# A change to a kernel

A Trainium2 kernel in raw Bass. Each change is traced through the code before it is run; then its result is given, and at the end why.

## The inputs

From the reference program:

~~~python
kernel_name = 'mk_conv_seq_d4_conv_nchw128_e1eb27'
~~~

The reference program's inputs, by name, type and shape:

~~~text
x: float32 [4, 128, 64, 64]
L0_conv_q_w: float32 [128, 128]
L0_conv_q_b: float32 [128]
L0_conv_v_w: float32 [128, 128]
L0_conv_v_b: float32 [128]
L0_conv_lw1_w: float32 [32, 128]
L0_conv_lw1_b: float32 [32]
L0_conv_lw2_w: float32 [1, 32]
L0_conv_lw2_b: float32 [1]
L0_conv_bw1_w: float32 [32, 128]
L0_conv_bw1_b: float32 [32]
L0_conv_bw2_w: float32 [1, 32]
L0_conv_bw2_b: float32 [1]
L0_conv_lin_w: float32 [128, 128, 3, 3]
L0_conv_lin_b: float32 [128]
L1_conv_W_in: float32 [128, 256]
L1_conv_K_conv: float32 [128, 1, 3, 3]
L1_conv_b_conv: float32 [128]
L1_conv_gamma: float32 [128]
L1_conv_beta: float32 [128]
L1_conv_W_dt: float32 [128, 136]
L1_conv_b_dt: float32 [136]
L1_conv_W_dtr: float32 [8, 128]
L1_conv_b_dtr: float32 [128]
L1_conv_A_log: float32 [128, 64]
L1_conv_D_param: float32 [128]
L1_conv_W_out: float32 [128, 128]
L2_conv_Wf: float32 [1, 128]
L2_conv_bf: float32 [1]
L2_conv_Wg: float32 [1, 128]
L2_conv_bg: float32 [1]
L2_conv_Wh: float32 [128, 128]
L2_conv_bh: float32 [128]
L3_conv_Win: float32 [512, 128]
L3_conv_conv_w: float32 [256, 1, 4]
L3_conv_conv_b: float32 [256]
L3_conv_Wx: float32 [40, 256]
L3_conv_Wdt: float32 [256, 8]
L3_conv_bdt: float32 [256]
L3_conv_A_log: float32 [256, 16]
L3_conv_D: float32 [256]
L3_conv_Wout: float32 [128, 256]
L3_conv_gn_w: float32 [128]
L3_conv_gn_b: float32 [128]
~~~

## The kernel

This version passes the check below. Parts that the changes do not touch are left out, as marked.

~~~python
from contextlib import ExitStack
import numpy as _np
import concourse.bass as bass
from concourse import mybir
F32 = mybir.dt.float32
BF16 = mybir.dt.bfloat16
ALU = mybir.AluOpType
ACT = mybir.ActivationFunctionType
AX = mybir.AxisListType
B, C, H, W = 4, 128, 64, 64
N = H * W
T = N // 128
BANK = 512
# ... lines 14 to 16 left out
    at, out = 0, {}
# ... lines 18 to 21 left out
MID = C // 4
# ... lines 23 to 25 left out
def sparse_attention_layer(nc, x, w, weights_in, first_in, rest_in):
    CH = 1024
# ... lines 28 to 37 left out
    with ctx:
        sb = lambda name, shape, dt=F32: ctx.enter_context(nc.sbuf_tensor("l0_" + name, shape, dt))
        sem = lambda name: ctx.enter_context(nc.semaphore("l0_" + name))
        wt = lambda name: w[:, L0_AT[name]]
        ident, ones = wt("ident"), wt("ones")
# ... lines 43 to 66 left out
        ps = ctx.enter_context(nc.psum_tensor("l0_ps", [128, 8, BANK], F32))
# ... lines 68 to 92 left out
        def _(pe):
# ... lines 94 to 99 left out
            with pe.Fori(0, B) as b:
# ... lines 101 to 126 left out
                for t in range(T):
                    p, at = t // 4 % 2, t // 8 * BANK + t % 4 * 128
                    own = slice(2 * MID * p, 2 * MID * (p + 1))
# ... lines 130 to 202 left out
        def _(act):
# ... lines 204 to 207 left out
            with act.Fori(0, B) as b:
# ... lines 209 to 220 left out
                def step(new, old, older, h):
# ... lines 222 to 231 left out
                    def copy(g):
                        act.wait_ge([even_mm, odd_mm][g % 2], (b * T + old) * (G // 2) + g // 2 + 1 + TURNED_CREDIT)
                        act.wait_ge(av_mm, (b * T + old) * G + g - 1 + AV_CREDIT)
                        nc.scalar.activation(attnT[:, g % 2, :], ps[:, 4 + g % 2, :],
                                             ACT.Copy).then_inc([even_out, odd_out][g % 2], 1)
# ... lines 237 to 242 left out
                    def out():
                        act.wait_ge(av_mm, (b * T + older) * G + G + AV_CREDIT)
                        nc.scalar.activation(y[:, ds(older * 2 + 1, 2), 1:W + 1],
                                             ps[:, 6 + h, 0:128].rearrange("p (a c) -> p a c", a=2),
                                             ACT.Copy).then_inc(o_out, 1)
# ... lines 248 to 379 left out
PARTS = 3
SEL = 32
# ... lines 382 to 386 left out
def scan_layer(nc, x, w, sel, weights_in, conv_weights):
    CH = 1024
    NC = N // CH
    NCH = B * NC
    PAIRS = S1 // 2
    BLK = CH // 128
    HS, DS, CS, XS = 4, 4, 5, 4
    ctx = ExitStack()
    with ctx:
        sb = lambda name, shape, dt=F32: ctx.enter_context(nc.sbuf_tensor("l1_" + name, shape, dt))
        sem = lambda name: ctx.enter_context(nc.semaphore("l1_" + name))
        wt = lambda name: w[:, L1_AT[name]]
        ident = wt("ident")
        half = lambda j: slice(j * BANK, (j + 1) * BANK)
# ... lines 401 to 403 left out
        hc = sb("hc", [128, CS, CH])
        decay = sb("decay", [128, DS, CH])
        xt = sb("xt", [128, XS, BANK])
        u = sb("u", [128, 2, CH])
        delta = sb("delta", [128, 2, CH])
        du = sb("du", [128, 2, CH])
        duT = sb("duT", [128, 2, BLK, 128])
# ... lines 411 to 427 left out
        ps = ctx.enter_context(nc.psum_tensor("l1_ps", [128, 8, BANK], F32))
        flat = lambda a: ps[:, a:a + 2, :].rearrange("p a b -> p (a b)")
        even_in, odd_in, y_sum = flat(0), flat(2), flat(4)
# ... lines 431 to 442 left out
        delta_ready = sem("delta_ready"); du_ready = sem("du_ready"); duT_mm = sem("duT_mm"); duT_out = sem("duT_out")
        conv_mm = sem("conv_mm"); silu_out = sem("silu_out"); g_out = sem("g_out")
        b_mm = sem("b_mm"); inp_done = sem("inp_done"); xt_ready = sem("xt_ready"); xt_mm = sem("xt_mm")
        decay_ready = sem("decay_ready"); scan_done = sem("scan_done"); kept = sem("kept")
        c_in = [sem(f"c_in_{i}") for i in range(CS)]
        hc_done = sem("hc_done"); sum_mm = sem("sum_mm"); y_out = sem("y_out"); yg_ready = sem("yg_ready")
        out_mm = sem("out_mm"); residual_done = sem("residual_done")
        def at_least(engine, signal, count):
            if count > 0:
                engine.wait_ge(signal, count)
# ... lines 453 to 458 left out
        def _(sp):
# ... lines 460 to 462 left out
            def load_row(K, q):
# ... lines 464 to 467 left out
                sp.dma_start(hc[:, unit % CS, :], rows_dram[unit:unit + 1, :].broadcast_to([128, CH]))\
                    .then_inc(c_in[unit % CS], 16)
# ... lines 470 to 477 left out
        def _(pe):
# ... lines 479 to 508 left out
            def prep_c(K, p, j):
# ... lines 510 to 513 left out
                nc.tensor.matmul(prep_ps[0:S1, :], wt("c_w"), u[:, p, half(j)], start=True, stop=True).then_inc(bc_mm, 1)
# ... lines 515 to 529 left out
            def prep_duT(K, p, j):
# ... lines 531 to 534 left out
                else:
                    pe.wait_ge(duT_out, 2 * K + 1)
# ... lines 537 to 555 left out
            def project(K, j):
# ... lines 557 to 561 left out
                elif K + 2 == NCH:
                    pe.wait_ge(duT_out, 2 * NCH)
                else:
                    pe.wait_ge(residual_done, 2 * K)
                nc.tensor.matmul(prep_ps, wt("out_w"), yg[:, half(j)], start=True, stop=True).then_inc(out_mm, 1)
            def broadcast_B(P, p):
                k = P % PAIRS
                if k == 0:
                    pe.wait_ge(stack_ready, P // PAIRS + 1)
# ... lines 571 to 583 left out
            def add_state(unit):
                K, q = divmod(unit, S1)
                if q == 0:
                    at_least(pe, y_out, K)
                pe.wait_ge(hc_done, unit + 1)
                for j in range(2):
                    ins = nc.tensor.matmul(y_sum[:, half(j)], ident, hc[:, unit % CS, half(j)], start=q == 0,
                                           stop=q == S1 - 1)
                ins.then_inc(sum_mm, 1)
# ... lines 593 to 648 left out
        def _(act):
            def u_copy(K, p, j):
# ... lines 651 to 653 left out
                nc.scalar.activation(u[:, p, half(j)], prep_ps, ACT.Identity).then_inc(u_out, 1)
            def roots(K):
# ... lines 656 to 658 left out
                nc.scalar.activation(root[:], root[:], ACT.Exp, scale=-0.5).then_inc(root_ready, 1)
# ... lines 660 to 688 left out
            def soft_exp(K, p):
# ... lines 690 to 693 left out
                nc.scalar.activation(z1[:], z1[:], ACT.Exp, scale=-1.0).then_inc(exp_ln, 1)
# ... lines 695 to 701 left out
            def duT_copy(K, p, j):
                act.wait_ge(duT_mm, 2 * K + j + 1)
                nc.scalar.activation(duT[:, p, 4 * j:4 * j + 4, :].rearrange("p t d -> p (t d)"), prep_ps,
                                     ACT.Identity).then_inc(duT_out, 1)
            def silu(K, j):
# ... lines 707 to 709 left out
                nc.scalar.activation(cg[:, half(j)], conv_ps, ACT.Silu, bias=wt("conv_b")).then_inc(silu_out, 1)
                nc.scalar.preload_act_table_set("natural_log_exp_and_others")
            def decays(unit, p):
                K, q = divmod(unit, S1)
                if q == 0:
                    act.wait_ge(delta_ready, K + 1)
                at_least(act, scan_done, unit - DS + 1)
                nc.scalar.activation(decay[:, unit % DS, :], delta[:, p, :], ACT.Exp,
                                     scale=wt("A")[:, q:q + 1]).then_inc(decay_ready, 1)
            def odd_input(P, p):
                K, k = divmod(P, PAIRS)
                if k == 0:
                    act.wait_ge(duT_out, 2 * K + 2)
                    act.wait_ge(bt_ready, K + 1)
                for hf in range(2):
                    at_least(act, xt_mm, 2 * P + hf - XS + 1)
                    for t in range(4):
                        blk = 4 * hf + t
                        ins = nc.scalar.activation(xt[:, (2 * P + hf) % XS, t * 128:(t + 1) * 128], duT[:, p, blk, :],
# ... lines 729 to 732 left out
            nc.scalar.activation(wt("A"), wt("A"), ACT.Exp).then_inc(A_ready, 1)
# ... lines 734 to 755 left out
            for K in range(NCH):
                p = K % 2
                for k in range(PAIRS):
                    P = K * PAIRS + k
                    if P + 1 < NCH * PAIRS:
                        own = p if k + 1 < PAIRS else 1 - p
                        decays(2 * P + 2, own)
                        odd_input(P + 1, own)
                        decays(2 * P + 3, own)
# ... lines 765 to 793 left out
        def _(pool):
            def squares(K, p):
                pool.wait_ge(u_out, 2 * K + 2)
                at_least(pool, delta_ready, K)
                nc.gpsimd.tensor_tensor(usq[:], u[:, p, :], u[:, p, :], ALU.mult).then_inc(squared, 1)
            def split_rest(K):
                pool.wait_ge(part_ready, 2 * K + 1)
                own = rest[0:PARTS * SEL, :]
                nc.gpsimd.tensor_tensor(own, own, part[:], ALU.subtract).then_inc(rest_ready, 1)
# ... lines 803 to 806 left out
            def soft_max(K, p):
                pool.wait_ge(exp_ln, 3 * K + 3)
                nc.gpsimd.tensor_tensor(delta[:, p, :], delta[:, p, :], z2[:], ALU.add).then_inc(low_ready, 1)
# ... lines 810 to 812 left out
            def soft_sum(K, p):
                pool.wait_ge(low_ready, 2 * K + 2)
                nc.gpsimd.tensor_tensor(delta[:, p, :], delta[:, p, :], z3[:], ALU.add).then_inc(delta_ready, 1)
            def input_rate(K, p):
                pool.wait_ge(delta_ready, K + 1)
                pool.wait_ge(u_ready, 2 * K + 2)
                nc.gpsimd.tensor_tensor(du[:, p, :], delta[:, p, :], u[:, p, :], ALU.mult).then_inc(du_ready, 1)
            def add_conv(K):
                pool.wait_ge(g_out, 2 * K + 2)
                pool.wait_ge(y_out, K + 1)
                nc.gpsimd.tensor_tensor(yg[:], yg[:], cg[:], ALU.add).then_inc(yg_ready, 1)
            def product(unit):
                pool.wait_ge(c_in[unit % CS], 16 * (unit // CS) + 16)
                pool.wait_ge(scan_done, unit + 1)
                nc.gpsimd.tensor_tensor(hc[:, unit % CS, :], h[:, unit % HS, :], hc[:, unit % CS, :],
                                        ALU.mult).then_inc(hc_done, 1)
# ... lines 829 to 835 left out
            for K in range(NCH):
                p = K % 2
                for k in range(PAIRS):
                    P = K * PAIRS + k
# ... lines 840 to 860 left out
        def _(dve):
# ... lines 862 to 873 left out
            def scale_u(K, p, j):
                dve.wait_ge(rstd_mm, 2 * K + j + 1)
                part_u = u[:, p, half(j)]
# ... lines 877 to 883 left out
            def gate_conv(K, j):
                dve.wait_ge(silu_out, 2 * K + j + 1)
                part_g = cg[:, half(j)]
                nc.vector.scalar_tensor_tensor(out=part_g, in0=conv_ps, scalar=wt("conv_b"), in1=part_g, op0=ALU.add,
                                               op1=ALU.mult).then_inc(g_out, 1)
            def add_y(K, p):
                dve.wait_ge(sum_mm, (K + 1) * S1)
                at_least(dve, out_mm, 2 * K)
                nc.vector.scalar_tensor_tensor(out=yg[:], in0=u[:, p, :], scalar=wt("D"), in1=y_sum, op0=ALU.mult,
                                               op1=ALU.add).then_inc(y_out, 1)
            def residual(K, j):
                dve.wait_ge(out_mm, 2 * K + j + 1)
                own = x[:, K * CH + j * BANK:K * CH + (j + 1) * BANK]
                nc.vector.tensor_tensor(own, own, prep_ps, ALU.add).then_inc(residual_done, 1)
            def even_input(P, p):
                if P % PAIRS == 0:
                    dve.wait_ge(du_ready, P // PAIRS + 1)
                dve.wait_ge(b_mm, P + 1)
                nc.vector.tensor_tensor(even_in, du[:, p, :], even_in, ALU.mult).then_inc(inp_done, 1)
            def scan(P, odd):
                unit = 2 * P + odd
                K, q = divmod(unit, S1)
                if odd:
# ... lines 907 to 910 left out
                dve.wait_ge(decay_ready, unit + 1)
                at_least(dve, hc_done, unit - HS + 1)
                before = carry[:, q:q + 1] if K % NC else zero[:]
                nc.vector.tensor_tensor_scan(h[:, unit % HS, :], decay[:, unit % DS, :], odd_in if odd else even_in,
# ... lines 915 to 927 left out
            nc.vector.tensor_scalar(wt("A"), wt("A"), -1.0, None, ALU.mult).then_inc(setup, 1)
# ... lines 929 to 937 left out
            for K in range(NCH):
                p = K % 2
                for k in range(PAIRS):
                    P = K * PAIRS + k
# ... lines 942 to 945 left out
                    if P + 1 < NCH * PAIRS:
                        even_input(P + 1, p if k + 1 < PAIRS else 1 - p)
# ... lines 948 to 970 left out
def rank_one_attention_layer(nc, x, w, weights_in, x_dram):
    BANK_ORDER = [*range(1, NB), 0]
    ctx = ExitStack()
    with ctx:
        sb = lambda name, shape, dt=F32: ctx.enter_context(nc.sbuf_tensor("l2_" + name, shape, dt))
        sem = lambda name: ctx.enter_context(nc.semaphore("l2_" + name))
# ... lines 977 to 991 left out
        ps = ctx.enter_context(nc.psum_tensor("l2_ps", [128, 8, BANK], F32))
# ... lines 993 to 995 left out
        exp_ready = sem("exp_ready"); hs_ready = sem("hs_ready"); tile_mm = sem("tile_mm"); sum_mm = sem("sum_mm")
# ... lines 997 to 999 left out
        def _(sp):
            for b in range(B):
                for j in range(0, NB, 2):
                    sp.wait_ge(bank_free, NB + b * NB + j + 2)
                    at = slice(b * N + j * BANK, b * N + (j + 2) * BANK)
# ... lines 1005 to 1007 left out
        def _(pe):
            pe.sem_inc(tile_mm, 2)
            pe.wait_ge(weights_in, 16)
            with pe.Fori(0, B) as b:
# ... lines 1012 to 1022 left out
                for n, j in enumerate(BANK_ORDER):
# ... lines 1024 to 1030 left out
                def tile(t, s, start=False, stop=False):
                    pe.wait_ge(hs_ready, b * T + t + 1)
                    for j in range(NB):
                        ins = nc.tensor.matmul(ps[:, j, :], hs[:, s, :], E[:, s, j * BANK:(j + 1) * BANK], start=start,
                                               stop=stop)
                        if stop:
                            ins.then_inc(sum_mm, 1)
# ... lines 1038 to 1044 left out
                pe.wait_ge(sum_mm, b * NB + NB)
                pe.sem_inc(tile_mm, 1)
        @block.scalar
        def _(act):
            act.wait_ge(weights_in, 16)
            with act.Fori(0, B) as b:
                for n, j in enumerate(BANK_ORDER):
# ... lines 1052 to 1055 left out
                with act.Fori(0, T - 1, 2) as t:
                    for s in range(2):
                        act.wait_ge(tile_mm, b * T + t + s + 1)
                        nc.scalar.activation(E[:, s, :], g[:], ACT.Exp, scale=f[:, ds(t + s, 1)],
# ... lines 1060 to 1062 left out
        def _(dve):
            dve.sem_inc(bank_free, NB)
            dve.wait_ge(weights_in, 16)
            with dve.Fori(0, B) as b:
                nc.vector.tensor_copy(xb[:], x[:, ds(b * N, N)]).then_inc(xb_ready, 1)
                for n, j in enumerate(BANK_ORDER):
# ... lines 1069 to 1085 left out
                for n, j in enumerate(BANK_ORDER):
# ... lines 1087 to 1097 left out
                for j in range(NB):
                    dve.wait_ge(sum_mm, b * NB + j + 1)
# ... lines 1100 to 1103 left out
TI = DI // 128
S3 = 16
# ... lines 1106 to 1110 left out
C_AT = ODD_AT + S3 // 2
L3_WEIGHTS = [("u_w", DI), ("z_w", DI), ("bc_w", TI * 128), ("dtr_w", DI), ("out_w", DI), ("ident", C),
              ("A", TI * S3), ("conv_b", TI), ("dtr_b", TI), ("D", TI), ("gn_w", 1), ("gn_b", 1),
              ("group_mean", C), ("below_top", 2), ("minus_one", 1)]
L3_AT, L3_WIDTH = columns(L3_WEIGHTS)
def two_way_scan_layer(nc, x_dram, w, w3, conv3, sel, weights_in, retired, out):
    L = B * N
    CH = 1024
    NCH = L // CH
    NK = 2 * NCH
    NS = NK * TI
    PAIRS = S3 // 2
    BLK = CH // 128
    HS, DS, CS, XS = 4, 4, 5, 4
    ctx = ExitStack()
    with ctx:
        sb = lambda name, shape, dt=F32: ctx.enter_context(nc.sbuf_tensor("l3_" + name, shape, dt))
        sem = lambda name: ctx.enter_context(nc.semaphore("l3_" + name))
        rows_dram = nc.dram_tensor("l3_rows_dram", [NK * S3, CH], F32, kind="Internal").ap()
# ... lines 1130 to 1132 left out
        ident = wt("ident")
        col = lambda name, i, n=1: w[:, L3_AT[name].start + i:L3_AT[name].start + i + n]
        half = lambda j: slice(j * BANK, (j + 1) * BANK)
        taps = sb("taps", [128, K3, DI])
        ring = sb("ring", [128, (HS + DS + CS) * CH])
        slots = lambda at, n: ring[:, at * CH:(at + n) * CH].rearrange("p (s n) -> p s n", s=n)
        h, decay, hc = slots(0, HS), slots(HS, DS), slots(HS + DS, CS)
        xw = sb("xw", [128, 3, CH + PAD])
        xt = sb("xt", [128, XS, BANK])
# ... lines 1142 to 1147 stand in the diff
        stack = sb("stack", [PARTS * SEL, 2, CH], BF16)
        z1, z2, z3 = (sb(f"z{i}", [128, CH]) for i in (1, 2, 3))
        yg = sb("yg", [128, 3, CH])
        rest = sb("rest", [128, CH])
        part = sb("part", [PARTS * SEL, CH], BF16)
# ... lines 1153 to 1155 left out
        carry = sb("carry", [128, TI * S3])
# ... lines 1157 to 1159 left out
        ps = ctx.enter_context(nc.psum_tensor("l3_ps", [128, 8, BANK], F32))
        flat = lambda a: ps[:, a:a + 2, :].rearrange("p a b -> p (a b)")
        even_in, odd_in, y_sum = flat(0), flat(2), flat(4)
        odd_bank = lambda hf: ps[:, 2 + hf, :]
        U, V = ps[:, 6, :], ps[:, 7, :]
# ... lines 1165 to 1169 left out
        stack_ready = sem("stack_ready"); rows_stored = sem("rows_stored"); bt_mm = sem("bt_mm"); bt_ready = sem("bt_ready")
        delta_mm = sem("delta_mm"); delta_out = sem("delta_out"); exp_ln = sem("exp_ln")
        max_ready = sem("max_ready"); low_ready = sem("low_ready"); delta_ready = sem("delta_ready")
        du_ready = sem("du_ready"); duT_mm = sem("duT_mm"); duT_out = sem("duT_out")
# ... lines 1174 to 1179 stand in the diff
        def at_least(engine, signal, count):
            if count > 0:
                engine.wait_ge(signal, count)
        def place(K):
            d, c = divmod(K, NCH)
            return (NCH - 1 - c) * CH if d else c * CH
        forward = lambda K: K < NCH
        def keeps_before(P):
            d, i = divmod(P, NCH * TI * PAIRS)
            kept_pairs = (NCH - 1) * TI * PAIRS
# ... lines 1190 to 1194 left out
        with nc.Block() as block:
            @block.sync
            def _(sp):
# ... lines 1198 to 1206 left out
                def store_rows(K):
                    sp.wait_ge(rest_out, 2 * K + 2)
                    sp.dma_start(rows_dram[K * S3:(K + 1) * S3, :], rest[C_AT:C_AT + S3, :]).then_inc(rows_stored, 16)
                def load_c(S, q):
                    K = S // TI
                    unit = S * S3 + q
                    if q == 0 and S % TI == 0:
                        sp.wait_ge(rows_stored, 16 * K + 16)
# ... lines 1215 to 1220 stand in the diff
                    sp.dma_start(gate_dram[:, e * L + place(K):e * L + place(K) + CH], gate[:, e, :])\
                        .then_inc(gate_stored, 16)
                def load_gate(S):
                    K, e = divmod(S, TI)
# ... lines 1225 to 1234 left out
                    sp.wait_ge(recon_ready, 2 * K + 2)
                    sp.dma_start(recon_dram[:, place(K):place(K) + CH], recon[:]).then_inc(recon_stored, 16)
                sp.dma_start(w, w3).then_inc(weights_in, 16)
                sp.dma_start(conv_rows, conv3).then_inc(weights_in, 16)
# ... lines 1239 to 1244 stand in the diff
                        load_c(S, q)
                        if q == 2 and e == 1 and K + 1 < NK:
                            store_rows(K + 1)
                        if q == 3 and e == 0 and K > 1:
                            store_recon(K - 2)
                        if q == 4 and e == 0 and 3 <= K + 2 < NK:
                            load_x(K + 2)
                        if q == 6 and not forward(K):
# ... lines 1253 to 1258 stand in the diff
                load_recon(NK - 1)
                store_recon(NK - 1)
                sp.wait_ge(recon_stored, 16 * NK)
            @block.tensor
            def _(pe):
                def conv(n, some):
# ... lines 1265 to 1269 left out
                    for k in some:
                        at = j * BANK + (k if forward(K) else PAD - k)
                        ins = nc.tensor.matmul([U, V][j], taps[:, k, e * 128:(e + 1) * 128], xw[:, K % 3, at:at + BANK],
# ... lines 1273 to 1275 left out
                def project_z(S, j):
                    K, e = divmod(S, TI)
                    at = PAD + j * BANK
                    nc.tensor.matmul([V, U][j], col("z_w", e * 128, 128), xw[:, K % 3, at:at + BANK], start=True,
                                     stop=True).then_inc(z_mm, 1)
                def project_bc(K, j):
                    pe.wait_ge(u_out, 4 * K + 3 + j)
                    for e in range(TI):
                        ins = nc.tensor.matmul([U, V][j], col("bc_w", e * 128, 128), u[:, K % 2, e, half(j)],
                                               start=e == 0, stop=e == TI - 1)
                    ins.then_inc(bc_mm, 1)
                def turn_B(K):
                    pe.wait_ge(rest_out, 2 * K + 2)
                    for t in range(BLK):
                        ins = nc.tensor.transpose(V[:, t * SEL:(t + 1) * SEL], rest[DT_AT:128, t * 128:(t + 1) * 128],
                                                  w[DT_AT:128, L3_AT["ident"].start + DT_AT:L3_AT["ident"].stop])
                    ins.then_inc(bt_mm, 1)
                def project_delta(T, j):
                    e = T % TI
                    nc.tensor.matmul([V, U][j], w[DT_AT:DT_AT + R3, L3_AT["dtr_w"].start + e * 128:L3_AT["dtr_w"].start + (e + 1) * 128],
                                     rest[DT_AT:DT_AT + R3, half(j)], start=True, stop=True).then_inc(delta_mm, 1)
                def turn_du(T, j):
                    pe.wait_ge(du_ready, T + 1)
                    for t in range(4):
                        at = j * BANK + t * 128
                        ins = nc.tensor.transpose([V, U][j][:, t * 128:(t + 1) * 128], du[:, T % 2, at:at + 128], ident)
                    ins.then_inc(duT_mm, 1)
                def project_out(K, j):
                    pe.wait_ge(gated_ready, 2 * K + 2)
                    for e in range(TI):
                        ins = nc.tensor.matmul([U, V][j], col("out_w", e * 128, 128), yg[:, (K * TI + e) % 3, half(j)],
                                               start=e == 0, stop=e == TI - 1)
                    ins.then_inc(out_mm, 1)
                def broadcast_B(P):
                    S, r = divmod(P, PAIRS)
# ... lines 1311 to 1314 left out
                    for j in range(2):
                        ins = nc.tensor.matmul(even_in[:, half(j)], sel[:, r * 128:(r + 1) * 128], stack[:, K % 2, half(j)],
                                               start=True, stop=True)
                    ins.then_inc(b_mm, 1)
                def turn_back(P):
                    at_least(pe, scan_done, 2 * P)
                    for hf in range(2):
                        pe.wait_ge(xt_ready, 2 * P + hf + 1)
                        for t in range(4):
# ... lines 1324 to 1338 stand in the diff
                    more = S + 1 < NS
                    if r == 0 and more:
                        pe.wait_ge(duT_out, 2 * S + 2)
                        if e == 1:
                            pe.wait_ge(rest_out, 2 * K + 4)
# ... lines 1344 to 1387 left out
                    if r == 7 and more:
                        pe.wait_ge(duT_out, 2 * S + 3)
# ... lines 1390 to 1405 left out
                for n in (4, 5):
                    conv(n, range(K3))
                pe.wait_ge(u_out, 6)
                for j in range(2):
                    turn_du(0, j)
# ... lines 1411 to 1425 stand in the diff
            @block.scalar
            def _(act):
                def silu_u(n):
                    K, e, j = n // 4, n // 2 % 2, n % 2
                    act.wait_ge(u_mm, n + 1)
                    at_least(act, y_out, 2 * K + e - 3)
                    nc.scalar.activation(u[:, K % 2, e, half(j)], [U, V][j], ACT.Silu, bias=col("conv_b", e)).then_inc(u_out, 1)
                def silu_z(S, j):
# ... lines 1434 to 1437 left out
                    nc.scalar.activation(gate[:, e, half(j)], [V, U][j], ACT.Silu).then_inc(gate_out, 1)
                def exp_set():
                    nc.scalar.preload_act_table_set("natural_log_exp_and_others")
                def rest_copy(K, j):
# ... lines 1442 to 1446 left out
                    nc.scalar.activation(rest[:, half(j)], [U, V][j], ACT.Copy).then_inc(rest_out, 1)
# ... lines 1448 to 1455 left out
                def delta_copy(T, j):
                    act.wait_ge(delta_mm, 2 * T + j + 1)
                    nc.scalar.activation(delta[:, T % 2, half(j)], [V, U][j], ACT.Identity,
                                         bias=col("dtr_b", T % TI)).then_inc(delta_out, 1)
                def soft_exp(T):
                    act.wait_ge(delta_out, 2 * T + 2)
                    at_least(act, delta_ready, T)
                    nc.scalar.activation(z1[:], delta[:, T % 2, :], ACT.Abs)
                    act.drain()
                    nc.scalar.activation(z1[:], z1[:], ACT.Exp, scale=-1.0).then_inc(exp_ln, 1)
                def soft_log(T):
                    act.wait_ge(exp_ln, 3 * T + 1)
                    at_least(act, low_ready, T)
                    at_least(act, delta_ready, T)
                    nc.scalar.activation(z3[:], z1[:], ACT.Identity, bias=1.0)
                    act.drain()
                    nc.scalar.activation(z3[:], z3[:], ACT.Identity, bias=wt("minus_one")).then_inc(exp_ln, 1)
# ... lines 1473 to 1480 stand in the diff
                    nc.scalar.activation(recon[:, half(j)], [U, V][j], ACT.Copy).then_inc(recon_ready, 1)
                def decays(unit):
# ... lines 1483 to 1490 stand in the diff
                    K = S // TI
                    if r == 0:
                        act.wait_ge(duT_out, 2 * S + 2)
                        act.wait_ge(bt_ready, K + 1)
                    for hf in range(2):
                        at_least(act, xt_mm, 2 * P + hf - XS + 1)
                        for t in range(4):
                            ins = nc.scalar.activation(xt[:, (2 * P + hf) % XS, t * 128:(t + 1) * 128],
                                                       duT[:, S % 2, 4 * hf + t, :], ACT.Identity,
                                                       scale=BT[:, K % 2, 4 * hf + t, r:r + 1])
                        ins.then_inc(xt_ready, 1)
                def pieces(S, r):
                    K, e = divmod(S, TI)
                    n = 2 * S + 6
                    more = S + 1 < NS
                    if r == 0 and more:
                        for j in range(2):
                            delta_copy(S + 1, j)
                    if r == 1 and more:
                        soft_exp(S + 1)
                    if r == 1 and e == 1 and K + 1 < NK:
                        split_high(K + 1)
                    if r == 2 and more:
                        soft_log(S + 1)
                    if r == 3 and e == 1 and K + 1 < NK:
                        split_middle(K + 1)
                    if r == 2 and forward(K):
                        silu_u(n)
                        silu_z(S, 0)
                        exp_set()
                    if r == 4 and forward(K):
                        silu_u(n + 1)
                        silu_z(S, 1)
                        exp_set()
                    if r == 4 and not forward(K) and n < 4 * NK:
                        silu_u(n)
                        silu_u(n + 1)
                        exp_set()
                    if r == 6 and more:
                        for j in range(2):
                            duT_copy(S + 1, j)
                    if r in (5, 7) and e == 0 and K + 1 < NK:
                        rest_copy(K + 1, r // 7)
                    if r in (5, 7) and e == 1 and K and forward(K - 1):
                        result_copy(K - 1, r // 7)
                act.wait_ge(weights_in, 32)
                exp_set()
                nc.scalar.activation(wt("A"), wt("A"), ACT.Exp).then_inc(A_ready, 1)
# ... lines 1539 to 1558 left out
                for P in range(NS * PAIRS):
                    if P + 1 < NS * PAIRS:
# ... lines 1561 to 1563 left out
                    pieces(*divmod(P, PAIRS))
            @block.gpsimd
            def _(pool):
                def split_rest(K):
                    pool.wait_ge(part_ready, 2 * K + 1)
                    own = rest[0:PARTS * SEL, :]
                    nc.gpsimd.tensor_tensor(own, own, part[:], ALU.subtract).then_inc(rest_ready, 1)
# ... lines 1571 to 1577 left out
                def soft_sum(T):
                    pool.wait_ge(max_ready, T + 1)
                    pool.wait_ge(low_ready, T + 1)
                    nc.gpsimd.tensor_tensor(delta[:, T % 2, :], delta[:, T % 2, :], z3[:], ALU.add).then_inc(delta_ready, 1)
                def input_rate(T):
                    K, e = divmod(T, TI)
                    pool.wait_ge(delta_ready, T + 1)
                    pool.wait_ge(u_out, 4 * K + 2 * e + 2)
                    nc.gpsimd.tensor_tensor(du[:, T % 2, :], delta[:, T % 2, :], u[:, K % 2, e, :],
                                            ALU.mult).then_inc(du_ready, 1)
                def gating(S):
                    K, e = divmod(S, TI)
                    pool.wait_ge(y_out, S + 1)
# ... lines 1591 to 1595 left out
                def product(unit):
                    pool.wait_ge(c_in[unit % CS], 16 * (unit // CS) + 16)
                    pool.wait_ge(scan_done, unit + 1)
                    nc.gpsimd.tensor_tensor(hc[:, unit % CS, :], h[:, unit % HS, :], hc[:, unit % CS, :],
                                            ALU.mult).then_inc(hc_done, 1)
# ... lines 1601 to 1605 left out
                for P in range(NS * PAIRS):
                    S, r = divmod(P, PAIRS)
# ... lines 1608 to 1616 left out
                    if S + 1 < NS:
# ... lines 1618 to 1623 left out
                gating(NS - 1)
            @block.vector
            def _(dve):
                def bt_copy(K):
                    dve.wait_ge(bt_mm, K + 1)
                    turned = V[:, 0:BLK * SEL].rearrange("p (t n) -> p t n", t=BLK)
                    nc.vector.tensor_copy(BT[:, K % 2, :, :], turned[:, :, R3:R3 + S3 // 2]).then_inc(bt_ready, 1)
                def soft_max(T):
                    dve.wait_ge(exp_ln, 3 * T + 3)
                    own = delta[:, T % 2, :]
                    nc.vector.scalar_tensor_tensor(out=own, in0=own, scalar=0.0, in1=z2[:], op0=ALU.max,
                                                   op1=ALU.add).then_inc(max_ready, 1)
                def add_y(S):
                    K, e = divmod(S, TI)
                    dve.wait_ge(sum_mm, (S + 1) * S3)
                    if S >= 3:
                        dve.wait_ge(out_mm, 2 * ((S - 3) // TI) + 2)
                    nc.vector.scalar_tensor_tensor(out=yg[:, S % 3, :], in0=u[:, K % 2, e, :], scalar=col("D", e),
                                                   in1=y_sum, op0=ALU.mult, op1=ALU.add).then_inc(y_out, 1)
                def result(K, j):
# ... lines 1644 to 1646 left out
                    nc.vector.tensor_tensor(recon[:, half(j)], loaded[:, half(j)], [U, V][j], ALU.add).then_inc(recon_ready, 1)
                    dve.wait_ge(recon_ready, 2 * K + j + 1)
                    nc.vector.bn_stats(stats[:, place(K) // BANK + j, :], recon[:, half(j)])
                def even_input(P):
                    S, r = divmod(P, PAIRS)
# ... lines 1652 to 1655 left out
                def scan(P, odd):
                    unit = 2 * P + odd
                    S, q = divmod(unit, S3)
                    K, e = divmod(S, TI)
                    order = slice(None) if forward(K) else slice(None, None, -1)
                    if odd:
# ... lines 1662 to 1665 left out
                    dve.wait_ge(decay_ready, unit + 1)
                    at_least(dve, hc_done, unit - HS + 1)
                    before = carry[:, e * S3 + q:e * S3 + q + 1] if K % NCH else zero[:]
                    x_now = odd_in if odd else even_in
                    nc.vector.tensor_tensor_scan(h[:, unit % HS, order], decay[:, unit % DS, order], x_now[:, order],
                                                 before, ALU.mult, ALU.add).then_inc(scan_done, 1)
                def keep(unit):
                    S, q = divmod(unit, S3)
                    K, e = divmod(S, TI)
                    at = CH - 1 if forward(K) else 0
                    dve.wait_ge(scan_done, unit + 1)
                    nc.vector.tensor_copy(carry[:, e * S3 + q:e * S3 + q + 1], h[:, unit % HS, at:at + 1]).then_inc(kept, 1)
                def pieces(S, r):
                    K, e = divmod(S, TI)
                    if e == 1 and K + 1 < NK:
                        if r == 1:
                            bt_copy(K + 1)
                    if S + 1 < NS:
                        if r == 3:
                            soft_max(S + 1)
                    if r in (5, 7) and e == 1 and K and not forward(K - 1):
                        result(K - 1, r // 7)
                    if r == 3 and S == (NCH - 2) * TI:
                        dve.wait_ge(z_mm, 4 * (NCH - 3) + 4)
                        nc.vector.memset(xw[:, NCH % 3, CH:CH + PAD], 0.0).then_inc(pad_ready, 1)
# ... lines 1691 to 1697 left out
                nc.vector.tensor_scalar(wt("A"), wt("A"), -1.0, None, ALU.mult).then_inc(setup, 1)
# ... lines 1699 to 1701 left out
                for P in range(NS * PAIRS):
                    S, r = divmod(P, PAIRS)
# ... lines 1704 to 1707 left out
                    if P + 1 < NS * PAIRS:
# ... lines 1709 to 1712 left out
                    pieces(S, r)
                add_y(NS - 1)
# ... lines 1715 to 1725 left out
        with nc.Block() as block:
            @block.sync
            def _(sp):
                def load(i):
                    at = slice(i * FC, (i + 1) * FC)
# ... lines 1731 to 1791 left out
        sem = lambda name: ctx.enter_context(nc.semaphore(name))
# ... lines 1793 to 1818 left out
def packed(at, width, entries):
    w = _np.zeros((128, width), _np.float32)
# ... lines 1821 to 1824 left out
def column(a):
    return a[:, None]
def rows(a, n=128):
    return _np.broadcast_to(a[None, :], (n, a.shape[0]))
def layer0_arrays(q_w, q_b, v_w, v_b, lw1_w, lw1_b, lw2_w, lw2_b, bw1_w, bw1_b, bw2_w, bw2_b, lin_w, lin_b):
    return packed(L0_AT, L0_WIDTH, [
        ("q_w", 0, q_w.T), ("v_w", 0, v_w.T), ("branch_w1", 0, lw1_w.T), ("branch_w1", MID, bw1_w.T),
        ("branch_w2", 0, _np.concatenate([lw2_w.T, _np.zeros((MID, 1))] * 2)),
        ("branch_w2", 1, _np.concatenate([_np.zeros((MID, 1)), bw2_w.T] * 2)),
        ("lin_w", 0, lin_w.transpose(1, 2, 3, 0).reshape(C, 9 * C)), ("v_b", 0, rows(v_b)), ("q_b", 0, column(q_b)),
        ("branch_b1", 0, column(_np.concatenate([lw1_b, bw1_b] * 2))), ("branch_b2", 0, rows(lw2_b)),
        ("branch_b2", 1, rows(bw2_b)), ("lin_b", 0, column(lin_b)), ("ident", 0, _np.eye(128)),
        ("ones", 0, _np.ones((128, C)))])
def layer1_arrays(W_in, K_conv, b_conv, gamma, beta, W_dt, b_dt, W_dtr, b_dtr, A_log, D_param, W_out):
    by_unit = _np.arange(S1).reshape(2, S1 // 2).T.reshape(-1)
    even_B, odd_B, all_C = slice(R1, R1 + SEL), slice(R1 + SEL, R1 + S1), R1 + S1 + by_unit
    low_rank = _np.zeros((128, C), _np.float32)
    low_rank[DT_AT:DT_AT + R1] = W_dtr
    below_top = _np.zeros((128, 2), _np.float32)
    below_top[SEL:3 * SEL, 0] = 1
    below_top[2 * SEL:3 * SEL, 1] = 1
    entries = [("in_w", 0, W_in[:, :C]), ("bdt_w", DT_AT, W_dt[:, :R1]), ("c_w", 0, W_dt[:, all_C]),
               ("bt_w", 0, W_dt[:, odd_B]), ("bt_b", 0, rows(b_dt[odd_B])), ("dtr_w", 0, low_rank),
               ("out_w", 0, W_out), ("ident", 0, _np.eye(128)), ("ones", 0, _np.ones((128, 1))),
               ("A", 0, A_log[:, by_unit]), ("below_top", 0, below_top), ("minus_one", 0, _np.full((128, 1), -1)),
               ("bdt_b", 0, column(_np.concatenate([b_dt[even_B]] * PARTS + [b_dt[:R1]]))),
               ("c_b", 0, column(b_dt[all_C])), ("conv_b", 0, column(b_conv)), ("gamma", 0, column(gamma)),
               ("beta", 0, column(beta)), ("dtr_b", 0, column(b_dtr)), ("D", 0, column(D_param))]
    entries += [("bdt_w", a * SEL, W_dt[:, even_B]) for a in range(PARTS)]
    taps = rows(K_conv[:, 0].transpose(1, 2, 0).reshape(9 * C))
    return packed(L1_AT, L1_WIDTH, entries), _np.concatenate([W_in[:, C:], taps], 1)
def layer2_arrays(Wf, bf, Wg, bg, Wh, bh):
    return packed(L2_AT, L2_WIDTH, [("h_w", 0, Wh.T), ("f_w", 0, Wf.T), ("g_w", 0, Wg.T), ("h_b", 0, rows(bh)),
                                    ("f_b", 0, rows(bf)), ("g_b", 0, rows(bg))])
def layer3_arrays(Win, conv_w, conv_b, Wx, Wdt, bdt, A_log, D, Wout, gn_w, gn_b):
    by_unit = _np.arange(S3).reshape(2, S3 // 2).T.reshape(-1)
    B_rows, C_rows = Wx[R3:R3 + S3], Wx[R3 + S3:]
    entries = [("u_w", 0, Win[:DI].T), ("z_w", 0, Win[DI:].T), ("gn_w", 0, column(gn_w)),
               ("gn_b", 0, column(gn_b)), ("ident", 0, _np.eye(128))]
    for e in range(TI):
        own = slice(e * 128, (e + 1) * 128)
        for a in range(PARTS):
# ... lines 1867 to 1873 stand in the diff
        group_mean[first:first + GROUP, first:first + GROUP] = 1 / GROUP
    below_top = _np.zeros((128, 2), _np.float32)
    below_top[SEL:3 * SEL, 0] = 1
    below_top[2 * SEL:3 * SEL, 1] = 1
    low_rank = _np.zeros((128, DI), _np.float32)
    low_rank[DT_AT:DT_AT + R3] = Wdt.T
    entries += [("dtr_w", 0, low_rank), ("group_mean", 0, group_mean), ("below_top", 0, below_top),
                ("minus_one", 0, _np.full((128, 1), -1))]
    return packed(L3_AT, L3_WIDTH, entries), rows(conv_w[:, 0].T.reshape(K3 * DI))
def one_hot_rows():
    select = _np.zeros((PARTS * SEL, SEL, 128), _np.float32)
# ... lines 1885 to 1888 left out
def kernel(**inputs):
    import concourse.bacc as _bacc
    from concourse.bass_utils import run_bass_kernel_spmd as _run
    own = lambda layer: {k[len(layer) + 1:]: _np.asarray(v) for k, v in inputs.items() if k.startswith(layer)}
    w1, conv1 = layer1_arrays(**own("L1_conv"))
    w3, conv3 = layer3_arrays(**own("L3_conv"))
    arrays = {"x_in": _np.asarray(inputs["x"]), "w0": layer0_arrays(**own("L0_conv")), "w1": w1, "conv1": conv1,
              "w2": layer2_arrays(**own("L2_conv")), "w3": w3, "conv3": conv3, "one_hots": one_hot_rows()}
    arrays = {name: _np.ascontiguousarray(a) for name, a in arrays.items()}
# ... lines 1898 to 1904 left out
~~~

## The check

Each version is built for the chip and then run in the instruction-level simulator with its race detector on. The run must end, and the outputs must be finite and agree with the reference within bounds. A version can fail by a data race, a semaphore race, a deadlock, NaN or inf, wrong values, a read of memory that it has not written, or a refusal by the build. The simulator fills memory that was never written with NaN and refuses most reads of bytes that still belong to an earlier tile. The race detector takes semaphore waits and drains, with what follows from them, as order. Queue order serves between TensorE's matmuls and transposes, except in the row-tile case below; on another engine it does not order a compute instruction's write after an earlier compute instruction's read, whatever the distance. It also counts as data races, when nothing orders them, two engines on one PSUM bank and 32-partition quadrant, reads included; two matmuls from different row tiles of one tiling mode into one bank and quadrant; and two Pool instructions in which different Q7 cores both read or both write the same 16 partitions, the cores being counted from each operand's start partition. A wait on an engine's compute instruction covers its earlier compute instructions. Most reads of SBUF or PSUM bytes last written under another tensor's name are refused, padding included.

## Change 1, to the kernel above

~~~diff
--- before.py
+++ after.py
@@ -1142,6 +1142,7 @@
         u = sb("u", [128, 2, TI, CH])
         gate = sb("gate", [128, TI, CH])
         delta = sb("delta", [128, 2, CH])
+        crossed = sb("crossed", [128, 2, CH])
         du = sb("du", [128, 2, CH])
         duT = sb("duT", [128, 2, BLK, 128])
         BT = sb("BT", [128, 2, BLK, S3 // 2])
@@ -1174,6 +1175,7 @@
         b_mm = sem("b_mm"); inp_done = sem("inp_done"); xt_ready = sem("xt_ready"); xt_mm = sem("xt_mm")
         decay_ready = sem("decay_ready"); scan_done = sem("scan_done"); kept = sem("kept")
         c_in = [sem(f"c_in_{i}") for i in range(CS)]
+        crossed_in = [sem(f"crossed_in_{i}") for i in range(2)]
         hc_done = sem("hc_done"); sum_mm = sem("sum_mm"); y_out = sem("y_out"); gated_ready = sem("gated_ready")
         out_mm = sem("out_mm"); recon_ready = sem("recon_ready"); recon_stored = sem("recon_stored")
         recon_loaded = sem("recon_loaded")
@@ -1215,6 +1217,12 @@
                     at_least(sp, sum_mm, unit - CS + 1)
                     sp.dma_start(hc[:, unit % CS, :], rows_dram[K * S3 + q:K * S3 + q + 1, :].broadcast_to([128, CH]))\
                         .then_inc(c_in[unit % CS], 16)
+                def cross_delta(T):
+                    sp.wait_ge(delta_ready, T + 1)
+                    at_least(sp, decay_ready, S3 * (T - 1))
+                    for side in range(2):
+                        sp.dma_start(crossed[64 * side:64 * side + 64, T % 2, :],
+                                     delta[64 - 64 * side:128 - 64 * side, T % 2, :]).then_inc(crossed_in[T % 2], 16)
                 def store_gate(S):
                     K, e = divmod(S, TI)
                     sp.wait_ge(gate_out, 2 * S + 2)
@@ -1239,6 +1247,7 @@
                 for K in range(3):
                     load_x(K)
                 store_rows(0)
+                cross_delta(0)
                 for S in range(NS):
                     K, e = divmod(S, TI)
                     for q in range(S3):
@@ -1253,6 +1262,8 @@
                             load_gate(S)
                         if q == 8 and e == 0 and K and not forward(K - 1):
                             load_recon(K - 1)
+                        if q == 11 and S + 1 < NS:
+                            cross_delta(S + 1)
                         if q == 12 and forward(K):
                             store_gate(S)
                 store_recon(NK - 2)
@@ -1324,15 +1335,20 @@
                             ins = nc.tensor.transpose(odd_bank(hf)[:, t * 128:(t + 1) * 128],
                                                       xt[:, (2 * P + hf) % XS, t * 128:(t + 1) * 128], ident)
                         ins.then_inc(xt_mm, 1)
-                def add_state(unit):
-                    S, q = divmod(unit, S3)
-                    if q == 0:
+                def add_pair(P):
+                    S, r = divmod(P, PAIRS)
+                    if r == 0:
                         at_least(pe, y_out, S)
-                    pe.wait_ge(hc_done, unit + 1)
-                    for j in range(2):
-                        ins = nc.tensor.matmul(y_sum[:, half(j)], ident, hc[:, unit % CS, half(j)], start=q == 0,
-                                               stop=q == S3 - 1)
-                    ins.then_inc(sum_mm, 1)
+                    pe.wait_ge(hc_done, 2 * P + 2)
+                    lower, upper = slice(0, 64), slice(64, 128)
+                    for phase in range(2):
+                        for rows, j in ((lower, phase), (upper, 1 - phase)):
+                            for odd in range(2):
+                                to = rows if not odd else (upper if rows is lower else lower)
+                                ins = nc.tensor.matmul(ps[to, 4 + j, :], ident[rows, rows],
+                                                       hc[rows, (2 * P + odd) % CS, half(j)],
+                                                       start=r == 0 and phase == 0, stop=r == PAIRS - 1 and phase == 1)
+                    ins.then_inc(sum_mm, 2)
                 def pieces(S, r):
                     K, e = divmod(S, TI)
                     n = 2 * S + 6
@@ -1411,15 +1427,12 @@
                 broadcast_B(0)
                 for P in range(NS * PAIRS):
                     turn_back(P)
-                    if P:
-                        add_state(2 * P - 2)
                     pieces(*divmod(P, PAIRS))
                     if P + 1 < NS * PAIRS:
                         broadcast_B(P + 1)
                     if P:
-                        add_state(2 * P - 1)
-                for unit in range(2 * NS * PAIRS - 2, 2 * NS * PAIRS):
-                    add_state(unit)
+                        add_pair(P - 1)
+                add_pair(NS * PAIRS - 1)
                 pe.wait_ge(recon_ready, 2 * NK - 2)
                 for j in range(2):
                     project_out(NK - 1, j)
@@ -1473,8 +1486,8 @@
                     nc.scalar.activation(z2[:], z1[:], ACT.Ln, bias=1.0).then_inc(exp_ln, 1)
                 def duT_copy(T, j):
                     act.wait_ge(duT_mm, 2 * T + j + 1)
-                    nc.scalar.activation(duT[:, T % 2, 4 * j:4 * j + 4, :].rearrange("p t d -> p (t d)"), [V, U][j],
-                                         ACT.Copy).then_inc(duT_out, 1)
+                    nc.scalar.activation(duT[:, T % 2, 4 * j:4 * j + 4, :].rearrange("p t (s d) -> p t s d", s=2)[:, :, ::-1, :],
+                                         [V, U][j].rearrange("p (t s d) -> p t s d", t=4, s=2), ACT.Copy).then_inc(duT_out, 1)
                 def result_copy(K, j):
                     act.wait_ge(out_mm, 2 * K + j + 1)
                     at_least(act, recon_stored, 16 * K)
@@ -1483,8 +1496,10 @@
                     S, q = divmod(unit, S3)
                     if q == 0:
                         act.wait_ge(delta_ready, S + 1)
+                    if q == 1:
+                        act.wait_ge(crossed_in[S % 2], 32 * (S // 2) + 32)
                     at_least(act, scan_done, unit - DS + 1)
-                    nc.scalar.activation(decay[:, unit % DS, :], delta[:, S % 2, :], ACT.Exp,
+                    nc.scalar.activation(decay[:, unit % DS, :], (crossed if q % 2 else delta)[:, S % 2, :], ACT.Exp,
                                          scale=col("A", S % TI * S3 + q)).then_inc(decay_ready, 1)
                 def odd_input(P):
                     S, r = divmod(P, PAIRS)
@@ -1867,7 +1882,8 @@
             entries.append(("bc_w", e * 128 + a * SEL, B_rows[:S3 // 2, own].T))
         entries += [("bc_w", e * 128 + DT_AT, Wx[:R3, own].T), ("bc_w", e * 128 + ODD_AT, B_rows[S3 // 2:, own].T),
                     ("bc_w", e * 128 + C_AT, C_rows[by_unit][:, own].T), ("out_w", e * 128, Wout[:, own].T),
-                    ("A", e * S3, A_log[own][:, by_unit]), ("conv_b", e, column(conv_b[own])),
+                    ("A", e * S3, _np.where(_np.arange(S3) % 2, _np.roll(A_log[own][:, by_unit], 64, 0), A_log[own][:, by_unit])),
+                    ("conv_b", e, column(conv_b[own])),
                     ("dtr_b", e, column(bdt[own])), ("D", e, column(D[own]))]
     group_mean = _np.zeros((C, C), _np.float32)
     for first in range(0, C, GROUP):
~~~

### Trace

1. Hunks in order.
   - `crossed` is added: SBUF, `[128, 2, CH]`, 8 KiB per partition.
   - `crossed_in` is added: two semaphores.
   - `cross_delta(T)` is added on SP: two DMAs exchange the 64-partition halves of `delta[:, T % 2, :]` into `crossed[:, T % 2, :]`. It is called for T=0 before the loop and for S+1 at `q == 11`.
   - On PE, `add_state(unit)` becomes `add_pair(P)`: eight 64x64 matmuls into banks 4 and 5, then one `then_inc(sum_mm, 2)`. The PE loop calls it once per pair, at the end of trip P for pair P-1.
   - `duT_copy` writes its 64-column halves exchanged.
   - `decays` reads `crossed` for odd q, with a wait at q==1.
   - The host packing of `A` rolls odd columns by 64.

2. Space. `crossed` adds 8 KiB. Several allocations are left out, so no total can be formed.

3. Is the channel exchange consistent? For odd q the decay comes from `crossed`, whose partition 0 holds channel 64, and `A` column q is rolled by 64, so row 0 also holds channel 64. Both exponentials on `A` and the multiply by -1 act per element. Odd inputs come from `duT` through `xt` and a transpose back. With d exchanged in `duT`, the transposed result has channel 64 on partition 0. `duT` is read only by `odd_input` in the printed lines. `carry` is indexed by q, so each column keeps one orientation. The C row in `hc` is broadcast to all partitions. The exchange is consistent up to the sum.

4. Does `add_pair` undo the exchange? For rows=lower, even goes to lower and odd goes to upper. For rows=upper, even goes to upper and odd to lower. Every output quadrant pair of every bank gets one even and one odd term per pair. In phase 0 the lower rows serve bank 4 and the upper rows bank 5; in phase 1 they change over. With `start` at r==0 and phase 0: lower/even starts bank 4 lower, lower/odd starts bank 4 upper, upper/even starts bank 5 upper, and upper/odd starts bank 5 lower. Each bank x quadrant region is started once and every later matmul accumulates, so the arithmetic is right if the order holds.

5. Are the operands legal? `ident[rows, rows]` and `hc[rows, ...]` start at the same partition, 0 or 64, and the output starts at 0 or 64. The Trainium skill's TensorE page takes the row tile from the operands' start partition and the column tile from the output's. These are 64-row and 64-column tiles with N=512, which is one bank. No fault here.

6. SP buffers. `crossed` slot T%2 was last read by decays of slice T-2, whose units end at 16(T-1)-1. `at_least(sp, decay_ready, S3 * (T - 1))` covers them: T=2 waits for 16, T=3 for 32. `crossed_in[T % 2]` gains 32 per T, and the reader waits for `32 * (S // 2) + 32`: 32 for S=0 and 1, 64 for S=2. Only the full total passes, and the next pair of DMAs on that semaphore is issued after decays that follow the earlier wait. No semaphore race.

7. Can `delta_copy(T+2)` overwrite `delta` under the DMA? Act issues it at slice T+1, r=0. Before that, Act has passed the `q == 1` wait of slice T on the full DMA count. That wait closes the question.

8. Liveness. `load_c` for unit u waits `sum_mm >= u-4`. For u=2P+1 the need is 2P-3, and the count moves in twos, so pair P-2 (count 2P-2) must be done, which needs units only up to 2P-3. That is already loaded.
   At q=11 SP blocks on `delta_ready >= S+2` with units through 16S+11 loaded, so products through pair 5 can run. Act's `soft_log` comes at r=2 and DVE's `soft_max` at r=3; Pool's call site for `soft_sum` is left out. Act needs `duT_mm` at r=6, which itself depends on that delta, so the sum must come early in the slice. Act's first need of `crossed` for S+1 is unit 16(S+1)+1, issued at r=7. No printed cycle appears.

9. `duT_copy` APs. The output has dims p, t (4), s (2, step -64), d (64), and the input t, s, d in a PSUM bank. Both cover 512 elements, and each later dim steps inside the partition's row. Reading V or U under `duT_mm` is unchanged.

10. PSUM order inside `add_pair(0)`. The PE stream is:
   - phase 0: lower-row tile into bank 4 (lower, then upper partitions); upper-row tile into bank 5 (upper, then lower).
   - phase 1: lower-row tile into bank 5 (lower, then upper); upper-row tile into bank 4 (upper, then lower).

   Is something placed between the phase 0 `upper` matmuls into bank 5 and the phase 1 `lower` matmuls into bank 5? The only wait is `pe.wait_ge(hc_done, 2 * P + 2)` before the phase loop, and the only increment is `ins.then_inc(sum_mm, 2)` after it. There is neither a wait nor a drain between phases.
   Concretely, matmul 4 (rows 64-127, `to`=lower, `ps[0:64, 5, :]`) is followed directly by matmul 5 (rows 0-63, `to`=lower, `ps[0:64, 5, :]`). Same bank, same quadrants 0 and 1, different row tiles of the 64x64 mode.

11. Does queue order cover that? The PSUM page of the Trainium skill says different row tiles must not access one bank at the same time and that software must provide the synchronisation; the TensorE page says tiles in different row groups run concurrently, starting a few ns apart. Completion in program order does not prevent the overlap. The check's own rule gives queue order no force across row tiles. Matmul 3 against matmul 6 (bank 5, upper partitions) repeats the fault, as do the phase 0 lower matmuls against the phase 1 upper ones on bank 4. The phase split keeps neighbours apart only within one phase; the changeover is unordered.

12. Could an earlier failure come first? `add_pair(0)` runs at PE trip P=1, and everything before it (T=0 exchange, decays, scans, products) closed in steps 3 to 9. DVE reads banks 4 and 5 only after `sum_mm`, and `y_out` guards the restart at r==0, so no cross-engine collision precedes it.

13. Weighing. The channel exchange, the DMA slots and the semaphore counts hold. The certain fault is the change of row tile on banks 5 and 4 between phases, with no wait between, in every pair from the first. The forecast is a data race on a PSUM bank between two TensorE matmuls.

Verdict before the run: it fails with a data race (chance of passing: 8 in 100).

### Result

The version failed with a data race.

~~~text
PsumBankConflict: PSUM bank conflict (core 0): PE WRITE(l3_ps) and the earlier PE WRITE(l3_ps) both use PSUM bank 5, partitions 0-31, and nothing orders them: the earlier instruction is PE instruction #19724 and engine PE is only synchronized with PE instructions through #19708. PSUM collision: two Tensor Engine matmuls from different row tiles (stationary operands at SBUF partitions 64 and 0, tiling mode 64x64) write the same PSUM bank quadrant (partitions 0-63 and 0-63) without ordering. The PE array runs different row tiles of one tiling mode concurrently; on trn2 this is NRT error 1004 (PSUM_COLLISION) at 4 or more fp32 columns per matmul and silently wrong sums at 1-2 columns.
Prior Instruction I-38243 :  PE Matmult out=[dt.float32@l3_ps_set+2560:[[4096, 64], [1, 512]]] in=[dt.float32@l3_ring_set+861696:[[13312, 64], [1, 512]], dt.float32@w3_sb_set+102400:[[1579, 64], [1, 64]]] start_tensor_calc=True stop_tensor_calc=False tile_size=(64, 64) tile_position=(64, 0) 
Current Instruction I-38244 :  PE Matmult out=[dt.float32@l3_ps_set+2560:[[4096, 64], [1, 512]]] in=[dt.float32@l3_ring_set+8704:[[13312, 64], [1, 512]], dt.float32@w3_sb_set+1280:[[1579, 64], [1, 64]]] start_tensor_calc=False stop_tensor_calc=False tile_size=(64, 64) tile_position=(0, 0) 
~~~

## Trying a fix

Steps 10 and 11 name it: the message's I-38243 and I-38244, row tiles 64 and 0 on bank 5, are matmuls 4 and 5 of `add_pair(0)`. The changeover from phase 1 to the next pair's phase 0 has the same slip; both need completion waits.

~~~diff
--- before.py
+++ after.py
@@ -1177,4 +1177,5 @@
         c_in = [sem(f"c_in_{i}") for i in range(CS)]
         crossed_in = [sem(f"crossed_in_{i}") for i in range(2)]
+        phase_mm = sem("phase_mm")
         hc_done = sem("hc_done"); sum_mm = sem("sum_mm"); y_out = sem("y_out"); gated_ready = sem("gated_ready")
         out_mm = sem("out_mm"); recon_ready = sem("recon_ready"); recon_stored = sem("recon_stored")
@@ -1341,4 +1342,5 @@
                         at_least(pe, y_out, S)
                     pe.wait_ge(hc_done, 2 * P + 2)
+                    at_least(pe, sum_mm, 2 * P)
                     lower, upper = slice(0, 64), slice(64, 128)
                     for phase in range(2):
@@ -1349,4 +1351,7 @@
                                                        hc[rows, (2 * P + odd) % CS, half(j)],
                                                        start=r == 0 and phase == 0, stop=r == PAIRS - 1 and phase == 1)
+                        if phase == 0:
+                            ins.then_inc(phase_mm, 1)
+                            pe.wait_ge(phase_mm, P + 1)
                     ins.then_inc(sum_mm, 2)
                 def pieces(S, r):
~~~

`phase_mm` reaches P+1 when the fourth matmul ends, covering phase 0; `sum_mm` at 2P covers the previous pair. Both waits need only earlier PE work, so no cycle arises. `sum_mm` still counts whole pairs, as `load_c` needs. One semaphore is added. The main remaining risk is a fault hidden by this early stop, in the exchanged halves or the left-out call sites; the printed counts and orientations agree. Chance of passing: 84 in 100.

The patched version passed the check.

The patched version passed, as forecast; it was not run on a chip. The patch cures the fault: completion waits stand at both changes of row tile, and the exchange and the split into row tiles stay. It gives up the overlap across each change, with no other PE work placed between the phases. No run tested either wait alone, so the need for `at_least(pe, sum_mm, 2 * P)` rests on the code.

## Why change 1 failed

Steps 10 and 11 name the fault rightly. The rule is in the check and in the PSUM page of the Trainium skill: different row tiles of one tiling mode may not write one bank and quadrant without ordering, and queue order does not serve there. The old `add_state` used the full `ident`, one row tile, so queue order was enough. A chip is harmed too: the page measured error 1004 at 4 or more fp32 columns, and these matmuls have 512.

The trace in hindsight. The forecast before the run was right, and steps 10 and 11 decided it.

One side remark in step 3 is loosely worded: "Both exponentials on `A`". In `two_way_scan_layer` only one printed activation exponentiates `A`; the later one is over `delta` or `crossed`, with `A` as scale. The conclusion is unaffected.

Step 8's "issued at r=7" rests on left-out Act lines, and the place of `soft_sum` on left-out Pool lines. The pass of the patched version supports the channel exchange and the DMA counts.

The trace missed the twin between pairs, which no run showed by itself: phase 1 of pair P-1 ends in bank 4 from the upper rows, and phase 0 of pair P starts there from the lower rows. Bank 5 has the same change in the other direction. The wait for `hc_done` does not cover it, because loading the C row of unit 2P+1 asks only that pair P-2 be summed. At the first pair of a slice after the first, the wait for `y_out` already covers it, since `add_y` waits for the whole sum of the slice before; the added `sum_mm` wait matters only at the other pairs.

To carry over. When full-array matmuls are split into row tiles, list for each tiling mode every two successive writers of each PSUM bank and quadrant, across phases and across calls. Wherever the row tile changes between two writes of one tiling mode, check that the later write is ordered after the completion of the earlier one, by a direct wait, by an explicit drain or by a wait that follows from it through another engine, as the wait for `y_out` does.
